# A change to a kernel

A Trainium2 kernel in raw Bass. Each change is traced through the code before it is run; then its result is given, and at the end why.

## The inputs

The reference program's inputs, by name, type and shape:

~~~text
L0_attn_x: float32 [2, 1024, 128]
L0_attn_Wq: float32 [128, 128]
L0_attn_bq: float32 [128]
L0_attn_Wk: float32 [128, 128]
L0_attn_bk: float32 [128]
L0_attn_Wv: float32 [128, 128]
L0_attn_bv: float32 [128]
L0_attn_Wo: float32 [128, 128]
L0_attn_bo: float32 [128]
L0_ffn_router_w: float32 [128, 8]
L0_ffn_router_b: float32 [8]
L0_ffn_expert_up: float32 [8, 512, 128]
L0_ffn_expert_down: float32 [8, 128, 512]
L1_attn_norm_w: float32 [128]
L1_attn_x_proj_w: float32 [136, 128]
L1_attn_dt_proj_w: float32 [128, 8]
L1_attn_dt_proj_b: float32 [128]
L1_attn_A_log: float32 [128, 64]
L1_attn_D: float32 [128]
L1_attn_out_proj_w: float32 [128, 128]
L1_ffn_w_router: float32 [128, 8]
L1_ffn_b_router: float32 [8]
L1_ffn_w1: float32 [8, 128, 256]
L1_ffn_b1: float32 [8, 256]
L1_ffn_w2: float32 [8, 256, 128]
L1_ffn_b2: float32 [8, 128]
~~~

## The kernel

This version passes the check below. Parts that the changes do not touch are left out, as marked.

~~~python
from contextlib import ExitStack
import numpy as np
import concourse.bass as bass
from concourse import mybir
ACT = mybir.ActivationFunctionType
ALU = mybir.AluOpType
AX = mybir.AxisListType
F32 = mybir.dt.float32
F32R = mybir.dt.float32r
BF16 = mybir.dt.bfloat16
I32 = mybir.dt.int32
U32 = mybir.dt.uint32
P = 128
D = 128
B, S = 2, 1024
T = B * S
NT = T // P
TB = 512
NTB = T // TB
TPB = TB // P
# ... lines 21 to 33 left out
ST_ = S // P
# ... lines 35 to 62 left out
HT = NT // B
NTL = HT + E - 1
TOP = 2
NTG = TOP * HT + E - 1
# ... lines 67 to 69 left out
LATER = 16 * 20
# ... lines 71 to 76 left out
def build(nc, t_in, scratch, out):
    with ExitStack() as ctx:
# ... lines 79 to 87 left out
        stats = sb("stats", [P, TPB, 6])
# ... lines 89 to 99 left out
        bqkv = sb("bqkv", [P, 3 * D])
# ... lines 101 to 156 left out
        cos, sin = [table[:, n * ST_ * D // 2:(n + 1) * ST_ * D // 2].rearrange("p (i f) -> p i f", i=ST_) for n in range(2)]
        maskf = at(SIDE0 + 4096 + ST_ * D, 2 * P).rearrange("p (a b) -> p a b", a=2)
        kept = SIDE0
        gxt = [at(a0, NTG * D).rearrange("p (i d) -> p i d", d=D) for a0 in (2 * S, 19072)]
        gyg = [at(a0, TOP * HT * D).rearrange("p (k i d) -> p k i d", k=TOP, d=D) for a0 in (SIDE0, 19072 + NTG * D)]
# ... lines 162 to 167 left out
        xt = at(3 * T * 2, B * NTL * D).rearrange("p (b i d) -> p b i d", b=B, d=D)
# ... lines 169 to 179 left out
        qk = qkf.rearrange("p (i c d) -> p i c d", c=2, d=D)
        probT = qkf.rearrange("p (s h q) -> p s h q", s=2, h=HG)
        vflat = carve(T + P)
        vall = vflat[:, 0:T].rearrange("p (i d) -> p i d", d=D)
        ctxv = xn[:]
        padf = [carve(2 * ST_ * HG * HR // 2) for _ in range(2)]
        pads = [f.bitcast(BF16).rearrange("p (s i h c) -> p s i h c", s=2, i=ST_, h=HG) for f in padf]
        qpad, kpad = pads
        rests = [carve(ST_ * HG * HD).rearrange("p (i h c) -> p i h c", i=ST_, h=HG) for _ in range(2)]
# ... lines 189 to 194 left out
        vpad = carve(2 * ST_ * HG * 32).rearrange("p (s i h c) -> p s i h c", s=2, i=ST_, h=HG)
# ... lines 196 to 204 left out
        decayf = [carve(TU * W) for _ in range(2)]
        hsf = [carve(W) for _ in range(3)]
# ... lines 207 to 227 left out
        ps = ctx.enter_context(nc.psum_tensor("ps", [P, 8, 512], F32))
# ... lines 229 to 232 left out
        later_in = sem("later_in")
# ... lines 234 to 254 left out
        LN = {k: sem(f"ln_{k}") for k in (
            "step", "var_ready", "std_ready", "xn_ready", "tp_done", "xnT_ready")}
        GT = {k: sem(f"gt_{k}") for k in (
            "logits_done", "shifted", "picked", "counted", "slots_ready", "exp_done",
            "t1_done", "xT_ready", "weight_copied", "up_done", "act_done", "y_done", "y_copied", "added")}
# ... lines 260 to 264 left out
        RT = {k: sem(f"rt_{k}") for k in (
            "logits_done", "shifted", "picked", "counted", "slots_ready", "exp_done",
            "t1_done", "xT_ready", "up_done", "h_copied", "t2_done", "relu_done", "y_done", "y_copied", "added")}
        rows_moved = [sem("rows_moved0"), sem("rows_moved1")]
        ys_in = [sem("ys_in0"), sem("ys_in1")]
        xt_in = [[sem(f"xt_in{b}_{g}") for g in range(len(GLOADS))] for b in range(B)]
# ... lines 271 to 273 left out
        count = {"norm": 0, "turn": 0, "half": 0, "ghalf": 0}
        for n, (name, kind) in enumerate(PLAN):
            ready = NTB // B if n > 0 and PLAN[n - 1][1] in (0, 1) else 0
            stages.append({"name": name, "kind": kind, "ready": ready, **count})
            count["norm"] += NTB
            count["turn"] += NTB if kind != "scan" else 0
            count["ghalf"] += B if kind == 0 else 0
            count["half"] += B if kind == 1 else 0
        gelus = [st for st in stages if st["kind"] == 0]
        relus = [st for st in stages if st["kind"] == 1]
        stage_of = {st["kind"]: st for st in stages if st["kind"] in ("attention", "scan")}
        def tasks_of(st):
            return ["stats", "norm"] if st["kind"] == "scan" else ["stats", "norm", "turn"]
# ... lines 287 to 289 left out
        def rows_of(st, b):
            return [(st, w, g) for g in range(b * NTB // B, (b + 1) * NTB // B) for w in tasks_of(st)]
        GROUTED = ["glogits", "gpick", "gcount", "gslots"]
        ROUTED = ["rlogits", "rpick", "rcount", "rslots"]
        def gelu_tasks(st, nxt):
# ... lines 295 to 297 left out
            if st is gelus[0]:
                before = [k for b in range(B) for k in rows_of(st, b) + [t(w, b) for w in GROUTED]]
            else:
                before = []
                vector.update({0: [t("stats", 2)], 2: [t("norm", 2), t("stats", 3)], 4: [t("norm", 3)], 7: [t("gpick", 1)],
                               10: [t("gslots", 1)]})
# ... lines 304 to 329 stand in the diff
            "returned_copied", "s_done", "max_done", "max_part", "negmax_ready",
            "st_done", "exp_done", "cut", "pv_done", "o_copied", "o_turned", "o_summed", "o_normed", "ctxT_turned", "ctxT_ready",
            "proj_done", "proj_added")}
        SC = {k: sem(f"scan_{k}") for k in (
# ... lines 334 to 337 left out
            "y_copied", "y_turned", "yT_ready", "proj_done", "proj_added")}
        block = ctx.enter_context(nc.Block())
        s_blocks = [(h, group, w)
                    for group, w in [([(0, 0), (4, 1)], P), ([(1, 0), (5, 1)], 2 * P), ([(2, 0)], 3 * P),
                                     ([(3, 0)], 4 * P), ([(6, 1)], 3 * P), ([(7, 1)], 4 * P)]
                    + [([(i, 0)], 4 * P) for i in range(4, ST_)]
                    for h in range(HG)]
        NSB = len(s_blocks)
        steps = [(0, j) for j in range(4)] + [(1, j) for j in range(ST_)]
# ... lines 347 to 353 left out
        def order(prev, pre):
            blocks = [("s", 1, n) for n in range(NSB)] if pre else []
            share = [1 if m < NST - 2 else 0 for m in range(NST)]
            for m in range(NST):
# ... lines 358 to 364 left out
                elif prev:
# ... lines 366 to 380 left out
        after = [gelus[1]]
        early_tasks = rows_of(after[0], 0) + [(after[0], w, 0) for w in GROUTED]
        def task_bank(st, what, g):
            return (0 if what == "turn" else 1) if (st, what, g) in early_tasks else (6 if what == "turn" else 7)
        def route_bank(st, b):
            return task_bank(st, "glogits", b)
        def last():
            extra = {1: [("ctx", 0, 0)], 2: [("ctx", 0, 1), ("proj", 0, 0)], 3: [("proj", 0, 1)],
                     **{4 + n: [("task", 0, k) for k in m] for n, m in enumerate(((0, 1), (2, 3), (4, 5), (6, 7), (8,), (9,)))}}
            m = -1
            for what, k, n in order(True, False):
                if what == "st" and n % 2 == 0:
                    yield from extra.get(m, [])
# ... lines 394 to 400 stand in the diff
            yield from [("returned", 0, n) for n in range(NRE)]
        second_tasks = [(gelus[0], "gadd", 1)] + rows_of(stage_of["attention"], 1) + [(stage_of["attention"], "qkv", 1)]
        assert len(second_tasks) == 8
        closing = [("pv", -1, NST - 1), ("ocopy", -1, 1), ("oturn", -1, 1)]
        def units(go):
            def word(u):
                return u // NG * (ST_ * D) + u % NG * (HG * HD)
            def unit(items, u, first=False):
                go(items, u, u % 2, lambda k: word(u + k), first)
# ... lines 410 to 416 left out
        def _(sp):
            x_dram = t_in["x"].rearrange("(i p) d -> p i d", p=P)
            sp.dma_start(x[:, 0:TPB, :], x_dram[:, 0:TPB, :]).then_inc(first_in, 16)
            for dst, name in ((ident[:], "ident"), (rw[0][:], "rw0")):
                sp.dma_start(dst, t_in[name]).then_inc(first_in, 16)
            sp.dma_start(x[:, TPB:HT, :], x_dram[:, TPB:HT, :]).then_inc(x1_in, 16)
            sp.dma_start(rb[0][:], t_in["rb0"].partition_broadcast(P)).then_inc(route_in, 16)
            sp.dma_start(tables[:], t_in["tables"].partition_broadcast(P)).then_inc(route_in, 16)
            sp.dma_start(before_f, t_in["before"]).then_inc(route_in, 16)
            def clear(b):
                for i0, i1 in ((0, 8), (8, 16), (16, NTG)):
# ... lines 428 to 445 left out
            def gelu_put(m, b, stores):
                for i0, i1 in stores:
                    sp.wait_ge(GT["y_copied"], (B * m + b) * NTG + i1)
# ... lines 449 to 453 left out
            for dst, name in ((rw[1], "rw1"), (b1c, "b1")):
                sp.dma_start(dst[:], t_in[name]).then_inc(later_in, 16)
            sp.dma_start(rb[1][:], t_in["rb1"].partition_broadcast(P)).then_inc(later_in, 16)
            for dst, name in ((wqkv, "wqkv"), (wo, "wo"), (cos, "cos"), (sin, "sin"), (maskf, "masks")):
                sp.dma_start(dst[:], t_in[name]).then_inc(later_in, 16)
            for n, name in enumerate(("bq", "bk", "bv")):
                sp.dma_start(bqkv[:, n * D:(n + 1) * D], t_in[name].partition_broadcast(P)).then_inc(later_in, 16)
            sp.dma_start(bo[:], t_in["bo"].partition_broadcast(P)).then_inc(later_in, 16)
            for dst, name in ((xpw, "xpw"), (xpb, "xpb"), (dtw, "dtw"), (dtb, "dtb"), (dskip, "dskip"), (opw, "opw"),
                              (alog, "a_log")):
                sp.dma_start(dst[:], t_in[name]).then_inc(later_in, 16)
            sp.dma_start(nw[:], t_in["norm_w"].partition_broadcast(P)).then_inc(later_in, 16)
# ... lines 466 to 486 left out
            def relu_tiles(st):
# ... lines 488 to 493 left out
                def put(b, stores):
                    for i0, i1 in stores:
                        sp.wait_ge(RT["y_copied"], (st["half"] + b) * NTL + i1)
# ... lines 497 to 508 left out
            if "scan" in stage_of:
# ... lines 510 to 579 left out
                sp.dma_start(out.rearrange("(i p) d -> p i d", p=P)[:, b * HT:(b + 1) * HT, :], x[:, b * HT:(b + 1) * HT, :]
                             ).then_inc(stored, 16)
            sp.wait_ge(stored, 16 * (3 + B))
        xn_flat = xn[:].rearrange("p i d -> p (i d)")
# ... lines 584 to 590 stand in the diff
                    e.wait_ge(LN["xnT_ready"], n)
                bank = task_bank(st, what, g)
                if bank == 0:
                    e.wait_ge(AT["proj_added"], NTB // B)
                for j in range(TPB):
                    at = xn_flat[:, bass.ds(xn_at(st, g) + j * P, P)]
                    mm = e.transpose(ps[:, bank, j * P:(j + 1) * P], at, ident[:])
                mm.then_inc(LN["tp_done"], 1)
            elif what == "glogits":
                q, bank = st["ghalf"] + g, route_bank(st, g)
                e.wait_ge(LN["xnT_ready"], st["turn"] + NTB // B * (g + 1))
# ... lines 602 to 607 left out
            elif what == "gcount":
# ... lines 609 to 618 left out
            elif what == "rlogits":
                q = st["half"] + g
                e.wait_ge(LN["xnT_ready"], st["turn"] + NTB // B * (g + 1))
                if q == 0:
                    e.wait_ge(GT["slots_ready"], B * len(gelus))
# ... lines 624 to 629 left out
            elif what == "rcount":
# ... lines 631 to 633 left out
                to = ps[:, 7, HT * E:(2 * HT + 1) * E]
                e.matmul(to, before_b[:], chosen[:].rearrange("p i e -> p (i e)"), start=True, stop=False)
                for i in range(HT):
                    mm = e.matmul(to[:, (i + 1) * E:], ones_b[:], chosen[:, i:i + 1, :].to_broadcast([P, HT - i, E]),
                                  start=False, stop=(i == HT - 1))
                mm.then_inc(RT["counted"], 1)
# ... lines 640 to 654 stand in the diff
            for task in before:
                task_tensor(e, *task)
            m, of = st["ghalf"] // B, {}
            def keep(n):
                for i in range(n):
                    e.matmul(ps[:, 5, P:4 * P], identb[:], ones_b[:].unsqueeze(1).to_broadcast([P, 3, P]), start=True, stop=True)
            for s in range(B * NTG + 2):
                n = st["ghalf"] * NTG + s
                if s < B * NTG:
                    b, i = divmod(s, NTG)
                    if s == 0:
                        at_least(e, GT["y_copied"], n)
# ... lines 667 to 679 left out
                if 1 <= s <= B * NTG:
                    n1 = n - 1
                    b1, i1 = divmod(s - 1, NTG)
# ... lines 683 to 691 left out
                if s >= 2:
                    n2, ex = n - 2, of[s - 2]
                    e.wait_ge(GT["act_done"], n2 + 1)
                    at_least(e, GT["y_copied"], n2 - 1)
                    for c in range(nf):
                        mm = e.matmul(ps[:, 4 + n2 % 2, 0:P], ghT[:, n2 % 2, c * P:(c + 1) * P],
                                      wdn[:, bass.ds(ex, 1), c, :].rearrange("p e d -> p (e d)"), start=(c == 0), stop=(c == nf - 1))
# ... lines 699 to 711 stand in the diff
            e.wait_ge(pool_step, B2_STEPS)
            e.wait_ge(GT["y_copied"], len(gelus) * B * NTG)
            m, of = st["half"] // B, {}
            up1, dn1 = up1s[m], dn1s[m]
# ... lines 716 to 718 left out
            for first, last in runs:
                if first > 0:
                    for task in between:
                        task_tensor(e, *task)
                for s in range(first, last + 3):
                    n = st["half"] * NTL + s
                    if s < last:
                        b, i = divmod(s, NTL)
# ... lines 727 to 734 left out
                        if i == LOADS[g][0]:
                            e.wait_ge(xt_in[b][g], 16 * (len(gelus) + m + 1))
                        at_least(e, RT["xT_ready"], n)
                        e.transpose(ps[:, 5, 0:P], xt[:, b, i, :], ident[:]).then_inc(RT["t1_done"], 1)
                    if first + 1 <= s <= last:
                        n1 = n - 1
                        b1, i1 = divmod(s - 1, NTL)
# ... lines 742 to 746 left out
                    if first + 2 <= s <= last + 1:
# ... lines 748 to 753 left out
                    if s >= first + 3:
                        n3, ex = n - 3, of[s - 3]
                        e.wait_ge(RT["relu_done"], n3 + 1)
                        at_least(e, RT["y_copied"], n3)
# ... lines 758 to 763 left out
                    for task in along.get(s, []):
                        task_tensor(e, *task)
        def unit_tensor(e, items, u, par, first):
            for what, k, n in items:
# ... lines 768 to 776 left out
                                      qpad[:, vp, 4 * half + j, HP * pair:HP * pair + HP, :].rearrange("p h c -> p (h c)"),
                                      identb[:], start=True, stop=True)
                    mm.then_inc(AT["returned"], 1)
                elif what == "s":
                    h, group, w = s_blocks[n]
# ... lines 782 to 788 stand in the diff
                    for m, (i, half) in enumerate(group):
                        rows = slice(h % HP * HR, (h % HP + 1) * HR)
                        mm = e.matmul(ps[:, n % 2, m * w:(m + 1) * w], qT[vp][rows, i, h // HP, :],
                                      kT[v % 3][rows, 4 * half:4 * half + w // P, h // HP, :], start=True, stop=True)
                    mm.then_inc(AT["s_done"], 1)
                elif what == "st":
# ... lines 795 to 807 left out
                elif what == "pv":
# ... lines 809 to 823 left out
                elif what == "ctx":
# ... lines 825 to 828 left out
                elif what == "proj":
                    project(e, n, n)
                elif what == "task":
                    task_tensor(e, *early_tasks[n])
                elif what == "second":
                    if second_tasks[n][1] == "qkv":
                        for i in range(ST_, NT):
                            qkv_tile(e, i)
                        e.wait_ge(AT["qkv_taken"], 2 * (NT - ST_))
                    else:
                        task_tensor(e, *second_tasks[n])
                elif what == "oturn":
# ... lines 841 to 844 left out
        def context(e, g):
            for j in range(TPB):
                mm = e.transpose(ps[:, g % 2, j * P:(j + 1) * P], ctxv[:, TPB * g + j, :], ident[:])
            mm.then_inc(AT["ctxT_turned"], 1)
        def project(e, g, bank):
            e.wait_ge(AT["ctxT_ready"], g + 1)
            for j in range(TPB):
                i = TPB * g + j
                mm = e.matmul(ps[:, bank, j * P:(j + 1) * P], xnT[:, i * P:(i + 1) * P], wo[:], start=True, stop=True)
            mm.then_inc(AT["proj_done"], 1)
        def attention_tensor(e):
            e.sem_inc(AT["pv_done"], 2)
            def go(items, u, par, at, first=False):
                unit_tensor(e, items, u, par, first)
            go.engine = e
# ... lines 860 to 915 left out
        def state_turn(e, u):
            e.wait_ge(SC["y_copied"], u + 1)
            e.transpose(ps[:, 6 + u % 2, D:2 * D], ysb, ident[:]).then_inc(SC["y_turned"], 1)
        def scan_tensor(e):
            def turn_rows(g):
                e.wait_ge(SC["xr_ready"], TPB * (g + 1))
                for j in range(TPB):
                    mm = e.transpose(ps[:, g, j * P:(j + 1) * P], xr[:, TPB * g + j, :], ident[:])
# ... lines 924 to 931 left out
            def rows_b(g):
                for i in range(TPB * g, TPB * (g + 1)):
                    half = STATE * (1 - i // 8)
                    mm = e.matmul(ps[:, 4 + g, i % TPB * P:(i % TPB + 1) * P], ut[:, i * P:(i + 1) * P],
# ... lines 936 to 959 left out
            for g in range(NTB):
                e.wait_ge(SC["z_added"], g + 1)
                for j in range(TPB):
                    mm = e.transpose(ps[:, g, j * P:(j + 1) * P], xn[:, TPB * g + j, :], ident[:])
                mm.then_inc(SC["xn_turned"], 1)
            for g in range(NTB):
# ... lines 966 to 970 left out
                for j in range(TPB):
                    mm = e.transpose(ps[:, 4 + g, j * P:(j + 1) * P], ut[:, (TPB * g + j) * P:(TPB * g + j + 1) * P], ident[:])
                mm.then_inc(SC["u_turned"], 1)
            e.wait_ge(SC["xd_ready"], NTB)
            for i in range(NT):
                mm = e.matmul(ps[:, i // TPB, i % TPB * P:(i % TPB + 1) * P], xd[:, i * P:(i + 1) * P], opw[:],
# ... lines 977 to 1008 left out
            for i in range(NT):
                mm = e.matmul(ps[:, i // TPB, i % TPB * P:(i % TPB + 1) * P], yT[:, i * P:(i + 1) * P], opw[:],
                              start=True, stop=True)
                if i % TPB == TPB - 1:
                    mm.then_inc(SC["proj_done"], 1)
        def run_stages(e, attention, scan, gelu_mixture, relu_mixture):
            later = [n for n, st in enumerate(stages) if n > 0 or st["kind"] != 0][:1]
            for n, st in enumerate(stages):
                if n in later:
                    e.wait_ge(later_in, LATER)
                if st["kind"] == "attention":
                    attention(e)
                elif st["kind"] == "scan":
                    scan(e)
                else:
                    mixture = relu_mixture if st["kind"] == 1 else gelu_mixture
                    mixture(e, st, stages[n + 1] if n + 1 < len(stages) else None)
        @block.tensor
        def _(e):
            e.wait_ge(first_in, 16 * 3)
            run_stages(e, attention_tensor, scan_tensor, gelu_mixture_tensor, relu_mixture_tensor)
        def task_scalar(e, st, what, g):
            if what == "stats":
                e.wait_ge(LN["var_ready"], st["norm"] + g + 1)
                e.activation(std[:, 0:TPB], mv[:, 0:TPB, 1], ACT.Sqrt, bias=eps[:, 0:1]).then_inc(LN["std_ready"], 1)
            elif what == "turn":
                e.wait_ge(LN["tp_done"], st["turn"] + g + 1)
                bank = task_bank(st, what, g)
                e.copy(xnT[:, bass.ts(g, TB)], ps[:, bank, :]).then_inc(LN["xnT_ready"], 1)
            elif what == "gweights":
# ... lines 1039 to 1041 left out
            elif what == "rweights":
# ... lines 1043 to 1046 left out
        def gelu_mixture_scalar(e, st, nxt):
            before, _, along, _ = gelu_tasks(st, nxt)
            for task in before:
                task_scalar(e, *task)
                if st is gelus[0] and task[1:] == ("turn", 0):
                    e.wait_ge(route_in, 16 * 3)
                    e.copy(before_b[:], before_f).then_inc(identb_ready, 1)
            for s in range(B * NTG + 2):
                n = st["ghalf"] * NTG + s
                if s < B * NTG:
# ... lines 1057 to 1059 left out
                if 1 <= s <= B * NTG:
# ... lines 1061 to 1064 left out
                if s >= 2:
                    n2 = n - 2
                    b, i = divmod(s - 2, NTG)
                    e.wait_ge(GT["y_done"], n2 + 1)
                    e.copy(gxt[b][:, i, :], ps[:, 4 + n2 % 2, 0:P]).then_inc(GT["y_copied"], 1)
                for task in along.get(s, []):
# ... lines 1071 to 1077 stand in the diff
                if first > 0:
                    for task in between:
                        task_scalar(e, *task)
                for s in range(first, last + 3):
                    n = st["half"] * NTL + s
# ... lines 1083 to 1086 left out
                    if first + 2 <= s <= last + 1:
                        n2 = n - 2
                        b, i = divmod(s - 2, NTL)
# ... lines 1090 to 1098 left out
                    for task in along.get(s, []):
                        task_scalar(e, *task)
        def unit_scalar(e, items, u, par, first):
            for what, k, n in items:
# ... lines 1103 to 1108 left out
                elif what == "st":
# ... lines 1110 to 1119 left out
                elif what == "ctx":
                    e.wait_ge(AT["ctxT_turned"], n + 1)
                    e.copy(xnT[:, n * TB:(n + 1) * TB], ps[:, n % 2, :]).then_inc(AT["ctxT_ready"], 1)
                elif what == "task":
                    task_scalar(e, *early_tasks[n])
                elif what == "second":
                    if second_tasks[n][1] == "qkv":
# ... lines 1127 to 1129 left out
                elif what == "ocopy":
                    e.wait_ge(AT["pv_done"], NST * v + (4, NST)[n] + 2)
                    e.copy(oT[:, n, :], ps[:, 6 + n, :]).then_inc(AT["o_copied"], 1)
        def take_qkv(e):
            for i in range(ST_, NT):
                e.wait_ge(AT["qkv_done"], i + 1)
                e.copy(qk[:, i].rearrange("p c d -> p (c d)"), ps[:, qkv_bank(i), 0:2 * D]).then_inc(AT["qkv_taken"], 1)
                e.copy(vall[:, i, :], ps[:, qkv_bank(i), 2 * D:3 * D]).then_inc(AT["qkv_taken"], 1)
        def attention_scalar(e):
            e.sem_inc(AT["exp_done"], 2)
            e.activation(alog[:], alog[:], ACT.Exp).then_inc(alog_exp, 1)
            def go(items, u, par, at, first=False):
                unit_scalar(e, items, u, par, first)
            go.engine = e
# ... lines 1144 to 1170 left out
        def state_copy(e, u):
# ... lines 1172 to 1174 left out
            e.copy(ysb, ps[:, 6 + u % 2, 0:D]).then_inc(SC["y_copied"], 1)
# ... lines 1176 to 1183 left out
        def scan_scalar(e):
            for task in opening_tasks(stage_of["scan"]):
# ... lines 1186 to 1273 left out
        def _(e):
# ... lines 1275 to 1309 left out
        def _(e):
# ... lines 1311 to 1350 left out
            def attention_pool(e):
# ... lines 1352 to 1359 left out
                e.wait_ge(AT["qkv_taken"], 2 * (NT - ST_))
                q2 = qk[:, ST_:NT].rearrange("p i c d -> p i (c d)")
                e.tensor_tensor(q2, q2, bqkv[:, 0:2 * D].unsqueeze(1).to_broadcast([P, ST_, 2 * D]), ALU.add)
                v2 = vall[:, ST_:NT]
                pool_chain(e.tensor_tensor(v2, v2, bqkv[:, 2 * D:3 * D].unsqueeze(1).to_broadcast([P, ST_, D]), ALU.add))
# ... lines 1365 to 1372 left out
                def pool_go(items, u, par, at, first=False):
                    if not first and u < NU:
                        pool_unit(u, par, at)
                pool_go.engine = e
# ... lines 1377 to 1402 left out
            def clear_pads():
# ... lines 1404 to 1409 left out
                e.wait_ge(later_in, LATER)
                e.tensor_copy(causal[:, 3 * P:4 * P], maskf[:, 0, :]).then_inc(AT["causal_ready"], 1)
            def bias_parts():
                b2r, bias = b2p[0:NPART].rearrange("p e d -> p (e d)"), b2w.rearrange("p i d -> p (i d)")
                e.wait_ge(bias_in, 16)
                pool_chain(e.tensor_tensor(low_rows[0:NPART], ident[0:NPART, 1:2], ident[0:NPART, 2:3], ALU.add))
# ... lines 1416 to 1435 left out
            def gelu_mixture_pool(e, st, nxt):
# ... lines 1437 to 1456 left out
            def relu_mixture_pool(e, st, nxt):
# ... lines 1458 to 1473 left out
        def _(e):
            def link(ins):
                chained[0] += 1
                ins.then_inc(chain, 1)
                e.wait_ge(chain, chained[0])
            def task_vector(st, what, g):
                if what in ("rpick", "rslots", "rweights", "add"):
# ... lines 1481 to 1486 stand in the diff
                if st is gelus[0] and (what, g) == ("stats", 2):
                    e.wait_ge(x_in, 16)
                if what == "stats":
                    n = st["norm"] + g
                    if not (isinstance(n, int) and n == 0):
                        e.wait_ge(LN["xn_ready"], st["norm"] + g)
                        e.sem_inc(waited, 1)
                    for j in range(TPB):
                        ins = e.bn_stats(stats[:, j, :], xf[:, bass.ds(g * TB + j * P, P)])
                    ins.then_inc(LN["step"], 1)
                    e.wait_ge(LN["step"], n + 1)
                    e.sem_inc(waited, 1)
                    for j in range(TPB):
                        ins = e.bn_aggr(mv[:, j, :], stats[:, j, :])
                    ins.then_inc(LN["var_ready"], 1)
                elif what == "norm":
                    n = st["norm"] + g
                    e.wait_ge(LN["std_ready"], n + 1)
                    e.wait_ge(LN["var_ready"], n + 1)
                    turned = st["turn"] + g
                    if st["kind"] != "scan" and not (isinstance(turned, int) and turned == 0):
                        e.wait_ge(LN["tp_done"], turned)
                    if st["kind"] == 1 and st["half"] > 0 and g == 0:
                        e.wait_ge(SC["yT_ready"], NUN)
                    to = (xn_flat, xn_at(st, g))
                    e.reciprocal(rstd[:, 0:TPB], std[:, 0:TPB]).then_inc(rstd_ready, 1)
                    e.wait_ge(rstd_ready, n + 1)
                    if st["kind"] == "scan":
                        e.tensor_copy(allvar[:, blk], mv[:, 0:TPB, 1])
                        e.tensor_copy(allrstd[:, blk], rstd[:, 0:TPB])
                    for j in range(TPB):
                        ins = e.tensor_scalar(to[0][:, bass.ds(to[1] + j * P, P)], xf[:, bass.ds(g * TB + j * P, P)],
                                              mv[:, j, 0:1], rstd[:, j:j + 1], ALU.subtract, ALU.mult)
                    ins.then_inc(LN["xn_ready"], 1)
            def find_slots(counts, experts, ntl):
                link(e.tensor_tensor(fill_gt[:], counts[:, HT, :].unsqueeze(2).to_broadcast([P, E, E]),
                                     fills.unsqueeze(1).to_broadcast([P, E, E]), ALU.is_gt))
                link(e.tensor_reduce(ntiles[:], fill_gt[:], AX.X, ALU.add))
                link(e.tensor_tensor(fill_gt[:], upto, ntiles[:].unsqueeze(1).to_broadcast([P, E, E]), ALU.mult))
                link(e.tensor_reduce(end_at[:], fill_gt[:], AX.X, ALU.add))
                e.tensor_tensor(ended[:, 0:ntl], tile_at[:, 0:ntl].unsqueeze(2).to_broadcast([P, ntl, E]),
                                end_at[:].unsqueeze(1).to_broadcast([P, ntl, E]), ALU.is_ge)
                link(e.scalar_tensor_tensor(out=start_at[:], in0=ntiles[:], scalar=-float(P), in1=end_at[:],
                                            op0=ALU.mult, op1=ALU.add))
                e.tensor_reduce(nended[:, 0:ntl], ended[:, 0:ntl], AX.X, ALU.add)
                link(e.tensor_tensor(slog[:], counts[:, 0:HT, :], start_at[:].unsqueeze(1).to_broadcast([P, HT, E]), ALU.add))
                e.tensor_scalar(experts, nended[:, 0:ntl], E - 1.0, None, ALU.min)
            def top_vector(st, what, g):
                q, m = st["ghalf"] + g, st["ghalf"] // B
                wide = lambda v: v.unsqueeze(2).to_broadcast([P, HT, E])
                if what == "gpick":
# ... lines 1538 to 1540 left out
                    sh, second = gshift[:, g, :, 0:E], gshift[:, g, :, E:E + 1]
                    order = order_e.unsqueeze(1).to_broadcast([P, HT, E])
                    l = ps[:, route_bank(st, g), 0:HT * E].rearrange("p (i e) -> p i e", e=E)
                    link(e.tensor_tensor(slog[:], l, rb[0][:].unsqueeze(1).to_broadcast([P, HT, E]), ALU.add))
                    link(e.tensor_reduce(best8[:], slog[:], AX.X, ALU.max))
                    link(e.tensor_tensor(sh, slog[:], wide(best8[:]), ALU.subtract))
                    link(e.scalar_tensor_tensor(out=slog[:], in0=sh, scalar=0.0, in1=order, op0=ALU.is_lt, op1=ALU.add))
                    link(e.tensor_reduce(best8[:], slog[:], AX.X, ALU.min))
                    link(e.tensor_tensor(picks[0][:], slog[:], wide(best8[:]), ALU.is_equal))
                    link(e.scalar_tensor_tensor(out=slog[:], in0=picks[0][:], scalar=MASKED, in1=sh, op0=ALU.mult, op1=ALU.add))
                    link(e.tensor_reduce(second.rearrange("p i o -> p (i o)"), slog[:], AX.X, ALU.max))
                    link(e.tensor_tensor(slog[:], slog[:], second.to_broadcast([P, HT, E]), ALU.subtract))
                    e.sem_inc(GT["shifted"], 1)
                    link(e.scalar_tensor_tensor(out=slog[:], in0=slog[:], scalar=0.0, in1=order, op0=ALU.is_lt, op1=ALU.add))
                    link(e.tensor_reduce(best8[:], slog[:], AX.X, ALU.min))
                    link(e.tensor_tensor(picks[1][:], slog[:], wide(best8[:]), ALU.is_equal))
                    e.tensor_tensor(chosen[:, 0:HT, :], picks[0][:], picks[1][:], ALU.add).then_inc(GT["picked"], 1)
                elif what == "gslots":
                    e.wait_ge(GT["counted"], q + 1)
                    counts = ps[:, route_bank(st, g), HT * E:(2 * HT + 1) * E].rearrange("p (i e) -> p i e", e=E)
                    find_slots(counts, gexpert_of[:, g], NTG)
                    link(e.tensor_tensor(fill_gt[:], slog[:], picks[0][:], ALU.mult))
                    link(e.tensor_reduce(best8[:], fill_gt[:], AX.X, ALU.add))
                    link(e.tensor_copy(gslot_of[:, g, 0], best8[:]))
                    link(e.tensor_tensor(fill_gt[:], slog[:], picks[1][:], ALU.mult))
                    link(e.tensor_reduce(best8[:], fill_gt[:], AX.X, ALU.add))
                    e.tensor_copy(gslot_of[:, g, 1], best8[:]).then_inc(GT["slots_ready"], 1)
                elif what == "gweights":
                    e.wait_ge(GT["exp_done"], q + 1)
                    w = gweight[:, g]
                    link(e.tensor_reduce(w[:, 0], gshift[:, g, :, 0:E], AX.X, ALU.add))
# ... lines 1572 to 1574 left out
                elif what == "gadd":
                    e.wait_ge(grows_moved[g], GMOVE * (2 * m + 2))
                    for k in range(TOP):
                        for i in range(HT):
                            xs = x[:, g * HT + i, :]
                            e.scalar_tensor_tensor(out=xs, in0=gyg[g][:, k, i, :], scalar=gweight[:, g, k, i:i + 1], in1=xs,
                                                   op0=ALU.mult, op1=ALU.add).then_inc(GT["added"], 1)
                        e.wait_ge(GT["added"], (q * TOP + k + 1) * HT)
            def route_vector(st, what, g):
                q = st["half"] + g
                if what == "rpick":
                    e.wait_ge(RT["logits_done"], q + 1)
                    link(e.tensor_tensor(slog[:], ps[:, 7, 0:HT * E].rearrange("p (i e) -> p i e", e=E),
                                         rb[1][:].unsqueeze(1).to_broadcast([P, HT, E]), ALU.add))
# ... lines 1589 to 1592 left out
                    link(e.scalar_tensor_tensor(out=slog[:], in0=sh, scalar=0.0,
                                                in1=order_e.unsqueeze(1).to_broadcast([P, HT, E]), op0=ALU.is_lt, op1=ALU.add))
# ... lines 1595 to 1597 left out
                elif what == "rslots":
                    e.wait_ge(RT["counted"], q + 1)
                    counts = ps[:, 7, HT * E:(2 * HT + 1) * E].rearrange("p (i e) -> p i e", e=E)
                    find_slots(counts, expert_of[:, g], NTL)
                    link(e.tensor_tensor(slog[:], slog[:], chosen[:, 0:HT, :], ALU.mult))
                    link(e.tensor_reduce(best8[:], slog[:], AX.X, ALU.add))
                    e.tensor_copy(slot_of[:, g], best8[:]).then_inc(RT["slots_ready"], 1)
                elif what == "rweights":
                    e.wait_ge(RT["exp_done"], q + 1)
                    w = wtop[:, g]
                    link(e.tensor_reduce(w, shifted8[:, g], AX.X, ALU.add))
                    link(e.reciprocal(w, w))
                    link(e.tensor_scalar(w, w, 0.5, None, ALU.mult))
                elif what == "add":
# ... lines 1612 to 1614 left out
            def add_tile(st, b, i):
                e.wait_ge(rows_moved[b], MOVE * (2 * (st["half"] // B) + 2))
                xs = x[:, b * HT + i, :]
                e.scalar_tensor_tensor(out=xs, in0=yg[:, b, i, :], scalar=wtop[:, b, i:i + 1], in1=xs,
# ... lines 1619 to 1627 stand in the diff
                if st is gelus[0]:
                    e.memset(ones_b[:], 1.0)
                    link(e.memset(chosen[:], 0.0))
                for task in before:
                    task_vector(*task)
                m = st["ghalf"] // B
                for s in range(B * NTG + 2):
                    n = st["ghalf"] * NTG + s
                    if s < B * NTG:
                        b, i = divmod(s, NTG)
                        if s == 0:
                            e.wait_ge(weights_in, 16 * E)
                        ex = e.value_load(gexpert_of[0:1, b, i:i + 1], min_val=0, max_val=E - 1)
                        at_least(e, GT["up_done"], n - 1)
                        e.tensor_copy(gwup[:, n % 2, :], wup[:, bass.ds(ex, 1), :].rearrange("p e f -> p (e f)")
# ... lines 1643 to 1654 stand in the diff
                    if first > 0:
                        for task in between:
                            task_vector(*task)
                    for s in range(first, last + 3):
                        n = st["half"] * NTL + s
                        if first + 1 <= s <= last:
# ... lines 1661 to 1664 left out
                        if s >= first + 3:
                            n3 = n - 3
                            e.wait_ge(RT["y_done"], n3 + 1)
                            e.tensor_copy(yt[:, (s - 3) // NTL, (s - 3) % NTL, :], ps[:, 4, 0:P]).then_inc(RT["y_copied"], 1)
                        for task in along.get(s, []):
# ... lines 1670 to 1673 left out
            def add_projected(g, bank):
                e.wait_ge(AT["proj_done"], g + 1)
                xs = xf[:, g * TB:(g + 1) * TB]
                e.tensor_tensor(xs, xs, ps[:, bank, :], ALU.add).then_inc(AT["proj_added"], 1)
                e.wait_ge(AT["proj_added"], g + 1)
                xs = x[:, g * TPB:(g + 1) * TPB, :]
                link(e.tensor_tensor(xs, xs, bo[:].unsqueeze(1).to_broadcast([P, TPB, D]), ALU.add))
            def unit_vector(items, u, par, at, first):
                for what, k, n in items:
                    v, vp = u + k, (par + k) % 2
                    if what == "s":
# ... lines 1685 to 1688 left out
                        for m, (i, half) in enumerate(group):
                            at_max = i * HG * 2 + h * 2 + half
                            to, of = maxf[:, at_max:at_max + 1], ps[:, n % 2, m * w:(m + 1) * w]
                            if i // 4 == half:
                                ins = e.tensor_tensor_reduce(masked_s[n % 2][:, m * w:(m + 1) * w], of, causal[:, 4 * P - w:4 * P], 1.0, MASKED,
                                                             ALU.add, ALU.max, to)
# ... lines 1695 to 1710 left out
                    elif what == "proj":
                        add_projected(n, n)
                    elif what == "task":
                        task_vector(*early_tasks[n])
                    elif what == "second":
                        if second_tasks[n][1] != "qkv":
                            task_vector(*second_tasks[n])
                    elif what == "oturn":
# ... lines 1719 to 1724 left out
                        b, c0 = at(k) // (ST_ * D), at(k) % (ST_ * D)
                        e.tensor_tensor(
                            ctxv[:, b * ST_ + 4 * n:b * ST_ + 4 * n + 4, c0:c0 + HG * HD].rearrange("p i (h c) -> p i h c", h=HG),
                            o[:, :, :, 0:HD], osum[:].to_broadcast([P, 4, HG, HD]), ALU.mult).then_inc(AT["o_normed"], 1)
            def attention_vector(e):
                e.wait_ge(AT["qkv_copied"], 2 * ST_)
# ... lines 1731 to 1736 left out
                def go(items, u, par, at, first=False):
                    unit_vector(items, u, par, at, first)
                go.engine = e
# ... lines 1740 to 1742 left out
            def add_input(t, n):
# ... lines 1744 to 1754 left out
                e.tensor_tensor(to, to, of, ALU.add).then_inc(SC["added"], 1)
# ... lines 1756 to 1766 left out
            def scan_vector(e):
                for task in opening_tasks(stage_of["scan"]):
                    task_vector(*task)
                e.wait_ge(LN["xn_ready"], stage_of["scan"]["norm"] + NTB)
                link(e.tensor_tensor(std[:], allrstd[:], allrstd[:], ALU.mult))
                link(e.tensor_tensor(std[:], std[:], allvar[:], ALU.mult))
                e.tensor_scalar(veps[:], std[:], RMS_EPS, None, ALU.add).then_inc(SC["rms_ready"], 1)
# ... lines 1774 to 1779 left out
                def z_add(g):
                    e.wait_ge(SC["dt_done"], g + 1)
                    e.tensor_scalar(zt[:, parts[g]], ps[:, g, :], dtb[:, 0:1], None, ALU.add).then_inc(SC["z_added"], 1)
# ... lines 1783 to 1800 left out
                for g in range(NTB):
                    e.wait_ge(SC["ln_ready"], g + 1)
                    e.scalar_tensor_tensor(out=zt[:, parts[g]], in0=zt[:, parts[g]], scalar=0.0, in1=soft[:, parts[g]],
                                           op0=ALU.max, op1=ALU.add).then_inc(SC["dt_ready"], 1)
# ... lines 1805 to 1816 left out
                e.tensor_tensor(xf, xf, ps[:, 0:4, :].rearrange("p a b -> p (a b)"), ALU.add).then_inc(SC["prep_done"], 1)
# ... lines 1818 to 1826 left out
                for g in range(NTB):
                    e.wait_ge(SC["proj_done"], g + 1)
                    xs = xf[:, g * TB:(g + 1) * TB]
                    e.tensor_tensor(xs, xs, ps[:, g, :], ALU.add).then_inc(SC["proj_added"], 1)
# ... lines 1831 to 1848 left out
def kernel(**inputs):
# ... lines 1850 to 1881 left out
    scratch = {k: nc.dram_tensor(f"{k}_parts", v, BF16, kind="Internal").ap() for k, v in shapes.items()}
    scratch.update({f"{k}{b}": nc.dram_tensor(f"{k}{b}_rows", (NTG * P, D), F32, kind="Internal").ap()
# ... lines 1884 to 1887 left out
~~~

## The check

Each version is built for the chip and then run in the instruction-level simulator with its race detector on. The run must end, and the outputs must be finite and agree with the reference within bounds. A version can fail by a data race, a semaphore race, a deadlock, NaN or inf, wrong values, a read of memory that it has not written, or a refusal by the build. The simulator fills memory that was never written with NaN and refuses most reads of bytes that still belong to an earlier tile.

## Change 1, to the kernel above

~~~diff
--- before.py
+++ after.py
@@ -304,26 +304,36 @@
                 tensor.update({3: [t("turn", 2)], 5: [t("turn", 3)], 6: [t("glogits", 1)], 9: [t("gcount", 1)]})
                 scalar.update({1: [t("stats", 2)], 3: [t("turn", 2), t("stats", 3)], 5: [t("turn", 3)]})
             scalar[16], vector[17] = weights, weights
-            vector.update({40: [t("gadd", 0), (nxt, "stats", 0)], 43: [(nxt, "norm", 0), (nxt, "stats", 1)], 45: [(nxt, "norm", 1)]})
-            tensor.update({44: [(nxt, "turn", 0)], 46: [(nxt, "turn", 1)]})
-            scalar.update({42: [(nxt, "stats", 0)], 44: [(nxt, "turn", 0), (nxt, "stats", 1)], 46: [(nxt, "turn", 1)]})
+            vector.update({34: [t("gadd", 0), (nxt, "stats", 0)], 37: [(nxt, "norm", 0), (nxt, "stats", 1)], 39: [(nxt, "norm", 1)]})
+            tensor.update({38: [(nxt, "turn", 0)], 40: [(nxt, "turn", 1)]})
+            scalar.update({36: [(nxt, "stats", 0)], 38: [(nxt, "turn", 0), (nxt, "stats", 1)], 40: [(nxt, "turn", 1)]})
+            if nxt["kind"] == 1:
+                tensor.update({41: [(nxt, "rlogits", 0)], 43: [(nxt, "rcount", 0)]})
+                vector.update({42: [(nxt, "rpick", 0)], 44: [(nxt, "rslots", 0)]})
+            else:
+                for n in range(ST_ // 2):
+                    tensor.setdefault(40 + n, []).append((nxt, "qkv", n))
+                    vector.setdefault(41 + n, []).append((nxt, "qkv", n))
             return before, tensor, scalar, vector
         def relu_tasks(st, nxt):
             t = lambda w, g: (st, w, g)
             if st is relus[0]:
-                before = [t(w, 0) for w in ROUTED]
-                between = [(gelus[1], "gadd", 1)] + rows_of(st, 1) + [t(w, 1) for w in ROUTED]
+                before = []
+                between = [t(w, 1) for w in ROUTED]
                 runs = ((0, NTL), (NTL, B * NTL))
                 along = {5: [t("rweights", 0)], NTL + 5: [t("rweights", 1)]}
+                tensor, scalar, vector = dict(along), dict(along), dict(along)
+                tensor.update({11: [t("turn", 2)], 13: [t("turn", 3)]})
+                scalar.update({9: [t("stats", 2)], 11: [t("turn", 2), t("stats", 3)], 13: [t("turn", 3)]})
+                vector.update({7: [(gelus[1], "gadd", 1), t("stats", 2)], 10: [t("norm", 2), t("stats", 3)], 12: [t("norm", 3)]})
             else:
                 before = [k for b in range(B) for k in rows_of(st, b) + [t(w, b) for w in ROUTED]]
                 between = []
                 runs = ((0, B * NTL),)
-                along = {5: [t("rweights", 0), t("rweights", 1)]}
-            along[B * NTL + 2] = [t("add", n) for n in range(HT)]
-            if nxt:
-                along[B * NTL + 2] += rows_of(nxt, 0)
-            return before, between, runs, along
+                tensor, scalar, vector = [{5: [t("rweights", 0), t("rweights", 1)]} for _ in range(3)]
+            for engine in (tensor, scalar, vector):
+                engine[B * NTL + 2] = [t("add", n) for n in range(HT)] + (rows_of(nxt, 0) if nxt else [])
+            return before, between, runs, tensor, scalar, vector
         AT = {k: sem(f"att_{k}") for k in (
             "qkv_done", "qkv_copied", "qkv_taken", "rotated",
             "causal_ready", "pads_ready", "parts", "unit_split", "v_placed", "q_turned0", "q_turned1", "k_turned0", "k_turned1", "returned",
@@ -394,7 +404,7 @@
                     m += 1
                 yield what, k, n
         def opening():
-            second = {6: (0, 1), 10: (2,), 11: (3, 4), 15: (5,), 16: (6,), 20: (7,)}
+            second = {26: (0, 1), 29: (2,), 30: (3, 4), 33: (5,), 34: (6,), 36: (7,)}
             for n in range(NSB):
                 yield ("s", 0, n)
                 yield from [("second", 0, k) for k in second.get(n, ())]
@@ -584,7 +594,10 @@
         def xn_at(st, g):
             return g * TB if st["kind"] in ("scan", 0, 1) else 0
         def task_tensor(e, st, what, g):
-            if what == "turn":
+            if what == "qkv":
+                for i in (2 * g, 2 * g + 1):
+                    qkv_tile(e, i)
+            elif what == "turn":
                 n = st["turn"] + g
                 e.wait_ge(LN["xn_ready"], st["norm"] + g + 1)
                 if not (isinstance(n, int) and n == 0):
@@ -640,15 +653,18 @@
         def qkv_tile(e, i):
             e.wait_ge(LN["xnT_ready"], stage_of["attention"]["turn"] + i // TPB + 1)
             if i == 0:
+                e.wait_ge(later_in, LATER)
+            if 2 <= i < ST_:
+                e.wait_ge(AT["qkv_copied"], 2 * (i - 1))
+            elif ST_ <= i < ST_ + 4:
+                e.wait_ge(AT["qkv_copied"], 2 * ST_)
                 e.wait_ge(GT["y_copied"], B * NTG)
-            if 4 <= i < ST_ + 4:
-                e.wait_ge(AT["qkv_copied"], 2 * min(i - 3, ST_))
             elif i >= 4:
                 e.wait_ge(AT["qkv_taken"], 2 * (i - 3 - ST_))
             e.matmul(ps[:, qkv_bank(i), 0:3 * D], xnT[:, i * P:(i + 1) * P], wqkv[:],
                      start=True, stop=True).then_inc(AT["qkv_done"], 1)
         def qkv_bank(i):
-            return i % 4 + (0 if i < ST_ else 2)
+            return 6 + i % 2 if i < ST_ else 2 + i % 4
         def gelu_mixture_tensor(e, st, nxt):
             nf = F0 // P
             before, along, _, _ = gelu_tasks(st, nxt)
@@ -699,13 +715,9 @@
                     mm.then_inc(GT["y_done"], 1)
                 for task in along.get(s, []):
                     task_tensor(e, *task)
-            if nxt["kind"] == "attention":
-                e.wait_ge(later_in, LATER)
-                for n in range(ST_):
-                    qkv_tile(e, n)
         def relu_mixture_tensor(e, st, nxt):
             nf = F1 // P
-            before, between, runs, along = relu_tasks(st, nxt)
+            before, between, runs, along, _, _ = relu_tasks(st, nxt)
             for task in before:
                 task_tensor(e, *task)
             e.wait_ge(relu_weights_in, 32 * (st["half"] // B + 1))
@@ -782,7 +794,9 @@
                     if n == 0:
                         e.wait_ge(AT[f"q_turned{vp}"], 16 * (v // 2 + 1))
                         e.wait_ge(AT[f"k_turned{vp}"], 16 * (v // 2 + 1))
-                        if not (first and k == 0):
+                        if first and k == 0:
+                            e.wait_ge(GT["y_copied"], B * NTG)
+                        else:
                             e.wait_ge(AT["returned_copied"], NRE * v)
                     elif n >= 2:
                         e.wait_ge(AT["max_done"], NSB * v + n - 1)
@@ -1071,7 +1085,7 @@
                     task_scalar(e, *task)
         def relu_mixture_scalar(e, st, nxt):
             nf = F1 // P
-            before, between, runs, along = relu_tasks(st, nxt)
+            before, between, runs, _, along, _ = relu_tasks(st, nxt)
             for task in before:
                 task_scalar(e, *task)
             for first, last in runs:
@@ -1481,6 +1495,11 @@
                     return route_vector(st, what, g)
                 if what in ("gpick", "gslots", "gweights", "gadd"):
                     return top_vector(st, what, g)
+                if what == "qkv":
+                    if g == 0:
+                        e.wait_ge(later_in, LATER)
+                    qkv_bias(2 * g)
+                    return qkv_bias(2 * g + 1)
                 blk = bass.ds(g * TPB, TPB)
                 if st is gelus[0] and (what, g) == ("stats", 1):
                     e.wait_ge(x1_in, 16)
@@ -1619,9 +1638,9 @@
                                        op0=ALU.mult, op1=ALU.add).then_inc(RT["added"], 1)
             def qkv_bias(i):
                 e.wait_ge(AT["qkv_done"], i + 1)
-                e.tensor_tensor(qk[:, i].rearrange("p c d -> p (c d)"), ps[:, i % 4, 0:2 * D], bqkv[:, 0:2 * D],
+                e.tensor_tensor(qk[:, i].rearrange("p c d -> p (c d)"), ps[:, qkv_bank(i), 0:2 * D], bqkv[:, 0:2 * D],
                                 ALU.add).then_inc(AT["qkv_copied"], 1)
-                e.tensor_tensor(vall[:, i, :], ps[:, i % 4, 2 * D:3 * D], bqkv[:, 2 * D:3 * D],
+                e.tensor_tensor(vall[:, i, :], ps[:, qkv_bank(i), 2 * D:3 * D], bqkv[:, 2 * D:3 * D],
                                 ALU.add).then_inc(AT["qkv_copied"], 1)
             def gelu_mixture_vector(e, st, nxt):
                 before, _, _, along = gelu_tasks(st, nxt)
@@ -1643,12 +1662,8 @@
                                       ).then_inc(GT["weight_copied"], 1)
                     for task in along.get(s, []):
                         task_vector(*task)
-                if nxt["kind"] == "attention":
-                    e.wait_ge(later_in, LATER)
-                    for n in range(ST_):
-                        qkv_bias(n)
             def relu_mixture_vector(e, st, nxt):
-                before, between, runs, along = relu_tasks(st, nxt)
+                before, between, runs, _, _, along = relu_tasks(st, nxt)
                 for task in before:
                     task_vector(*task)
                 for first, last in runs:
~~~

### Trace

1. The diff, hunk by hunk.
 - `gelu_tasks`: gadd 0 and the next stage's rows 0 and 1 move six steps earlier (vector 34/37/39, tensor 38/40, scalar 36/38/40). If the next stage has kind 1, its batch 0 routing is added at 41 to 44. Otherwise four "qkv" tasks are added at tensor 40 to 43 and vector 41 to 44.
 - `relu_tasks`: the first relu stage's `before` becomes empty, batch 1 rows move into steps 7 to 13, and there are separate dicts per engine.
 - `opening`: the second tasks move to blocks 26 to 36.
 - `task_tensor`: a "qkv" task calls `qkv_tile` for tiles 2g and 2g+1.
 - `qkv_tile` and `qkv_bank`: new waits, and tiles below 8 move from banks 0-3 to banks 6 and 7.
 - Gelu tensor and vector mixtures: the closing qkv loops go.
 - `unit_tensor`: the first "s" block waits `GT["y_copied"]`.
 - `task_vector` and `qkv_bias`: the qkv task, and reads through `qkv_bank`.
 - The relu mixtures on three engines: unpacking of six returned values.

2. Step range. NT = 16, HT = 8 and NTG = 15 + E. E is left out; the old key 46 and bound B*NTG + 2 fit E = 8, which gives NTG = 23, s = 0..47 and NTL = 15. Keys 34 to 44 then lie in range. Relu keys 7 to 13 lie inside the first run, s = 0..17.

3. Unpacking. `return before, tensor, scalar, vector` is unchanged for gelu. Relu returns six values: tensor takes position four, scalar five, vector six. Each shown caller matches. Any Pool caller would be in left-out lines. Each dict gets its own entry at `B * NTL + 2`; the shared list values are not appended to. This closes.

4. Dict merging in the gelu hunk, for the first stage, whose next stage is attention (its `second_tasks` start with `gelus[0]`'s gadd 1). After `update`, tensor[40] = [(nxt,"turn",1)]. Then `tensor.setdefault(40 + n, []).append((nxt, "qkv", n))` with n = 0 appends to that list. Thus tensor[40] = [turn 1, qkv 0], then 41: qkv 1, 42: qkv 2, 43: qkv 3. Vector 41 to 44 are new keys, and so is each single-task list.

5. Can tensor and vector wait on each other for ever here? At tensor 41, tile 2 waits `qkv_copied` >= 2, which is both copies of tile 0, done by vector at 41. Vector reaches its step 41 tasks after `at_least(e, GT["up_done"], n - 1)`, which concerns up matmuls of earlier steps. Tile 3 waits 4, again from vector 41 (tile 1). Tile 7 at tensor 43 waits 12, copies of tiles 0 to 5, done by vector 43. Vector 43 needs tiles 4 and 5, issued at tensor 42. No cycle appears among these. Vector 41 waits `later_in`; the position of those loads among the sync engine's waits is partly left out, so a cycle through it cannot be decided.

6. PSUM banks for turn 1 and tile 0. For an attention task, `early_tasks` holds only `gelus[1]` tasks, so `task_bank` returns 6 for "turn". `qkv_bank(0)` = 6 + 0 % 2 = 6 as well. Turn 1 transposes four blocks into `ps[:, 6, 0:512]`, and the scalar engine reads them at its step 40: `e.copy(xnT[:, bass.ts(g, TB)], ps[:, bank, :])`. Tile 0 writes `ps[:, 6, 0:384]`. Does anything hold tile 0 until that copy is done?

7. The semaphore values. The first gelu stage adds NTB = 4 to `turn`, so the attention stage has turn = 4.
 - Turn 0: n = 4. Its copy raises `xnT_ready` to 5.
 - Turn 1: n = 5. `e.wait_ge(LN["xnT_ready"], n)` waits for 5, so bank 6 is free of turn 0. Then it raises `tp_done` to 6.
 - The scalar copy of turn 1 waits `tp_done` >= 4 + 1 + 1 = 6 and raises `xnT_ready` to 6 when complete.
 - Tile 0, next on the tensor queue: `e.wait_ge(LN["xnT_ready"], stage_of["attention"]["turn"] + i // TPB + 1)` = 4 + 0 + 1 = 5. That is already met before turn 1 began.
 - `if i == 0:` waits `later_in`, which counts DMA loads only.
 - `if 2 <= i < ST_` does not apply to i = 0; neither do the later branches.
 No wait of tile 0 depends on `xnT_ready` = 6.

8. Could another wait order them indirectly? Turn 1 and qkv 0 stand beside each other in one list, and `task_tensor` for "qkv" goes straight into `qkv_tile(e, 0)`. The only tensor waits after turn 1's transposes are the two in step 7. `later_in` is raised by DMAs that sync issues; nothing shown ties them to this copy, and a completed earlier count would pass at once. The copy itself can start only after turn 1's last transpose completes, and tile 0 follows that transpose immediately on the queue. In-order completion on TensorE orders the two writes, not the scalar engine's read between them.

9. Consequence. The matmul writes columns 0 to 383 of bank 6 while the scalar engine reads columns 0 to 511 of it. The Trainium skill's PSUM page says that TensorE writing and ScalarE reading one bank and quadrant at once is a collision that the hardware does not arbitrate, so a semaphore must guard the bank. Had the copy lost, `xnT` for tiles 4 to 7 would hold projections instead of transposes. The access pair is unordered in either case.

10. Other bank 6 and 7 reuses. Tile 1 uses bank 7, whose last users were batch 1's routing; vector read those counts in gslots, and tensor later depends on vector's weight copies. Tile 2 in bank 6 waits `qkv_copied` 2, which covers tile 0's readers. Tile 4 waits `xnT_ready` 6 for its operand. The second batch's turn in bank 6 waits `xn_ready` from a vector norm placed after all eight `qkv_bias` calls. These close.

11. Tiles 8 to 15: 2 + i % 4 gives banks 2 to 5, the same as before for these tiles. Tiles 8 to 11 wait `qkv_copied` 16 and `y_copied` 46, which covers banks 4 and 5. The first "s" block also waits `y_copied`, before using banks 0 and 1.

12. Gelu into relu: rlogits at 41 waits `xnT_ready` turn + 2 and uses bank 7, while the turn used bank 6, so the fault of step 7 does not recur. rcount reads `chosen` after rpick; its waits are left out. Whether `qk` and `vall` overlap the mixture's buffers now that the `y_copied` wait is gone for tiles 0 to 7 rests on left-out layout lines.

13. Weighing. The finding of steps 6 to 9 stands on printed lines alone: bank 6 is rewritten by qkv tile 0 with a wait of 5 where turn 1's copy signals 6. It is met in the first stage, on every schedule, as an unordered write against a read. The left-out matters of steps 5 and 12 are only possible. The forecast is a data race on PSUM bank 6, reported by the race detector; wrong values would be the next form of the same fault.

Verdict before the run: it fails with a data race (chance of passing: 5 in 100).

### Result

The version failed with a data race.

~~~text
PsumBankConflict: PSUM bank conflict (core 0): Activation READ(ps) and the earlier PE WRITE(ps) both use PSUM bank 6, partitions 0-31, and nothing orders them: the earlier instruction is PE instruction #448 and engine Activation is only synchronized with PE instructions through #447.
Prior Instruction I-3033 :  PE Matmult wait:S[later_in]>=320 out=[dt.float32@ps_set+3072:[[4096, 128], [1, 384]]] in=[dt.float32@wqkv_set:[[384, 128], [1, 384]], dt.float32@xnT_set:[[2048, 128], [1, 128]]] start_tensor_calc=True stop_tensor_calc=True tile_size=(128, 128) tile_position=(0, 0)  update:S[att_qkv_done]++1
Current Instruction I-16189 : ACT TensorCopy wait:S[ln_tp_done]>=6 out=[dt.float32@xnT_set+512:[[2048, 128], [1, 512]]] in=[dt.float32@ps_set+3072:[[4096, 128], [1, 512]]]  update:S[ln_xnT_ready]++1
~~~

## Trying a fix

Steps 6 to 9 found it: PE #448 is tile 0's matmul into bank 6, its printed wait being later_in 320; the Activation copy waiting ln_tp_done 6 is turn 1's. Tile 0 needs xnT_ready at turn + 2, which that copy raises.

~~~diff
--- before.py
+++ after.py
@@ -652,5 +652,5 @@
                 mm.then_inc(RT["counted"], 1)
         def qkv_tile(e, i):
-            e.wait_ge(LN["xnT_ready"], stage_of["attention"]["turn"] + i // TPB + 1)
+            e.wait_ge(LN["xnT_ready"], stage_of["attention"]["turn"] + max(i // TPB + 1, NTB // B))
             if i == 0:
                 e.wait_ge(later_in, LATER)
~~~

Tile 0 now waits for 6, raised when the scalar copy of turn 1 has read bank 6. That copy needs only turn 1's earlier transposes and scalar work of step 40, so no cycle is added. Later tiles in banks 6 and 7 already wait for their readers. A second fault may remain in left-out lines: the position of the later_in loads, the storage under qk and vall, or the relu mixture's use of bank 6. Chance of passing: 66 in 100.

The patched version passed the check.

The run confirms that waiting for both turn copies orders the pair, and no second fault shows; the patched version was not run on a chip. The patch cures the fault and keeps the change. The overlap of tile 0's matmul with turn 1's copy, which it removes, was the fault itself; tiles 1 to 3, queued behind tile 0, gain no further order. Another place is the key `40 + n`: later keys would separate the two tasks on the tensor queue, but they would order tile 0 after the copy only if a wait in between covers that copy; this is untested.

## Why change 1 failed

The deciding rule, from the Trainium skill's PSUM page, is that accesses of two engines to one bank and quadrant must be ordered. Before the change, tile 0 used bank 0 (`i % 4`) and came after all steps of the mixture, behind a `y_copied` wait, so it never shared turn 1's bank. On a chip, overlap in time could end in status 1004 and wrong reads (not run).

The trace in hindsight. Steps 6 to 8 decided it.

Step 9 is false in "`xnT` for tiles 4 to 7 would hold projections": the matmul writes columns 0 to 383, so only tiles 4 to 6 could; tile 7, in columns 384 to 511, stays a transpose.

Step 2's E = 8 was inferred from the old key 46 and the loop bound, since the line that sets E is left out. Steps 5 and 12 left doubts on `later_in` and on `qk`/`vall` overlap without the `y_copied` wait. The patched version keeps both arrangements, at the same steps, so the simulator finds no fault in them there; that settles nothing for the chip.

To carry over. When a change moves a write into a PSUM bank that another engine reads, check that some wait, its own or an earlier one on its queue, orders the write after that read wherever the two share a quadrant. The count that the write's own operand needs may not do so.
